# A change to a kernel

A Trainium2 kernel in raw Bass. Each change is traced through the code before it is run; then its result is given, and at the end why.

## The inputs

The reference program's inputs, by name, type and shape:

~~~text
L0_attn_hidden_states: float32 [8, 2048, 256]
L0_attn_w_q: float32 [256, 256]
L0_attn_w_k: float32 [256, 256]
L0_attn_w_v: float32 [256, 256]
L0_attn_w_o: float32 [256, 256]
L0_attn_gate: float32 [1]
L0_attn_memory: float32 [256, 256]
L0_attn_memory_norm: float32 [256]
L0_ffn_W_up: float32 [1024, 256]
L0_ffn_W_down: float32 [256, 1024]
L0_ffn_W_q: float32 [512, 256]
L0_ffn_keys: float32 [4, 64, 2, 64]
L0_ffn_down_embed: float32 [1024, 256]
L0_ffn_up_embed: float32 [1024, 256]
~~~

## The kernel

This version passes the check below. Parts that the changes do not touch are left out, as marked.

~~~python
import concourse.bass as bass
from concourse import mybir
from contextlib import ExitStack
import math
def sandwich_kernel(nc, hidden, w_q, w_k, w_v, w_o, gate, memory, memory_norm,
                    W_up, W_down, W_rq, keys, down_embed, up_embed, out):
    fp32 = mybir.dt.float32
    ALU = mybir.AluOpType
    ACT = mybir.ActivationFunctionType
    AX = mybir.AxisListType
    BATCH, SEQ, D = hidden.shape
    P = 128
    DC = D // P
    DX = D + 2
    TILES = BATCH * SEQ // P
    CHUNKS = SEQ // P
    INNER = W_up.shape[0]
    IC = INNER // P
    HEADS, NKEYS, SIDES, KDIM = keys.shape
    GROUPS = SIDES * HEADS
    EXPERTS = down_embed.shape[0]
    EC = EXPERTS // P
    XIN = EXPERTS // NKEYS
    TOP = 8
# ... lines 25 to 28 left out
    NEAR, WIDE = 2, 2
    FAR = TOP - NEAR
    NCAND = NEAR * TOP + FAR * WIDE
    LN_EPS = 1e-5
    EPS = 1e-6
    SLOTS = 8
    MID_SLOTS = 10
    EPS_COL = math.sqrt(D * LN_EPS)
# ... lines 37 to 39 left out
    LATE = TILES - 2
    TOPS = 3
# ... lines 42 to 47 stand in the diff
    with ctx:
        def sb(name, shape, dt=fp32):
            return ctx.enter_context(nc.sbuf_tensor(name, shape, dt))
        def sem(name):
            return ctx.enter_context(nc.semaphore(name))
# ... lines 53 to 57 left out
        wdownT = sb("wdownT", [P, IC, D])
        ue = sb("ue", [P, EC, D])
# ... lines 60 to 66 left out
        gtmp = sb("gtmp", [P, 4])
        ue_sum = sb("ue_sum", [P, EC])
# ... lines 69 to 81 stand in the diff
        sig = sb("sig", [P, 3, DC, 2, P])
        v_one = sb("v_one", [P, 2, DX])
# ... lines 84 to 91 left out
        cand, best = cand_best[:, :, 0:2 * NCAND], cand_best[:, :, 2 * NCAND:]
        cand_out = cand_best[:, :, NCAND:2 * NCAND]
        neg_max = sb("neg_max", [P, 2, HEADS])
        NC = HEADS * NCAND
        cdif = sb("cdif", [P, HEADS, NCAND + TOP])
        cmask = sb("cmask", [P, HEADS, NCAND])
# ... lines 98 to 107 left out
        xn2_blocks = sb("xn2_blocks", [P, D])
        xn2_way = nc.dram_tensor("xn2_way", [2, D, P], fp32).ap()
# ... lines 110 to 121 stand in the diff
        wup_in = wexp[:, 0:2, :].rearrange("p h n -> p (h n)").rearrange("p (c n) -> p c n", n=D)
        wdown_in = (w_blocks[:, :], g_parts[:, :, :, :].rearrange("p i c t -> p (i c t)"))
        keys_in = (sums[0:NKEYS, :, :, :].rearrange("p h x y -> p (h x y)")[:, 7 * DC * D:7 * DC * D + GROUPS * KDIM]
# ... lines 125 to 132 stand in the diff
        qk_ps = bank[1]
        last_ps = [bank[n].rearrange("p (c n) -> p c n", n=P) for n in (0, 3)]
        mem_ps = bank[2][:, 0:DX]
        ds_ps = banks[:, 1:3, 0:DX]
        den_ps = banks[:, 2:4, D]
        def two_tiles(b):
# ... lines 139 to 144 stand in the diff
        sc_ps = bank[5]
        d_ps = (bank[6], bank[7])
        down = banks[:, 6:8, :].rearrange("p b n -> p (b n)")
        u_ps = (bank[2], bank[1])
# ... lines 149 to 160 left out
        s_const = sem("constants_ready")
        s_set_ps = sem("setup_in_psum")
        s_set_sb = sem("setup_evicted")
# ... lines 164 to 203 left out
        s_cand_mask_ready = sem("cand_mask_ready")
        s_neg_max_ready = sem("neg_max_ready")
# ... lines 206 to 220 left out
        s_hidden_0_ready = sem("hidden_0_ready")
        s_hidden_1_ready = sem("hidden_1_ready")
# ... lines 223 to 228 stand in the diff
        s_x_stored = sem("x_stored")
        s_head_0_sums_ready = sem("head_0_sums_ready")
        s_head_0_prob_ready = sem("head_0_prob_ready")
        s_head_0_selected = sem("head_0_selected")
        s_head_0_weighed = sem("head_0_weighed")
        s_head_0_weights_ready = sem("head_0_weights_ready")
        s_head_1_sums_ready = sem("head_1_sums_ready")
        s_head_1_prob_ready = sem("head_1_prob_ready")
        s_head_1_selected = sem("head_1_selected")
        s_head_1_weighed = sem("head_1_weighed")
        s_head_1_weights_ready = sem("head_1_weights_ready")
        s_head_2_sums_ready = sem("head_2_sums_ready")
        s_head_2_prob_ready = sem("head_2_prob_ready")
        s_head_2_selected = sem("head_2_selected")
        s_head_2_weighed = sem("head_2_weighed")
        s_head_2_weights_ready = sem("head_2_weights_ready")
        s_head_3_sums_ready = sem("head_3_sums_ready")
        s_head_3_prob_ready = sem("head_3_prob_ready")
        s_head_3_selected = sem("head_3_selected")
        s_head_3_weighed = sem("head_3_weighed")
        s_head_3_weights_ready = sem("head_3_weights_ready")
# ... lines 250 to 263 left out
        LN_X, LN_O, LN_M, LN_Y = range(4)
        def wait(eng, s, value, most=None):
            value = value if most is None else min(value, most)
            if value > 0:
                eng.wait_ge(s, value)
        def moved(eng, sems, t, dmas, most=TILES, first=0):
            if first <= t < most:
                eng.wait_ge(sems[t % 2], 16 * dmas * len([u for u in range(first, t + 1) if u % 2 == t % 2]))
        def early(eng, kind, t):
            if (kind, t) in TURN:
                eng.wait_ge(s_early_sb, TURN[kind, t] + 1)
        def loaded(eng, t):
            if t < FIRST_X:
                eng.wait_ge(s_first_x[t], 16)
            else:
# ... lines 279 to 285 stand in the diff
                body([t if 0 <= t < TILES else None for t in range(step, step - STAGES, -1)],
                     STAGES + SLOTS <= step < KEPT)
# ... lines 288 to 301 left out
        def up_done(step):
            return step - 9
        def hidden_at(t):
# ... lines 305 to 312 stand in the diff
            return t % BATCH
        def chunk_of(t):
            return t // BATCH
# ... lines 316 to 321 left out
        def head(x, h):
            return x[:, h, :, :].rearrange("p x y -> p (x y)")
        def per_head(x, width):
            return x.unsqueeze(2).broadcast_to([P, HEADS, width])
# ... lines 326 to 330 left out
        SET_DOWN = SET_DE + len(parts)
        SET_ALL = SET_DOWN + IC // 2
# ... lines 333 to 337 left out
        for n, (dc, half, cols) in enumerate(parts):
# ... lines 339 to 352 left out
        def _(sp):
# ... lines 354 to 380 left out
            def gather(dst, way, s_in):
                for j in range(BLOCKS):
                    sp.dma_start(dst[j * BLOCK:(j + 1) * BLOCK, :, :],
                                 way.rearrange("(i q) (j n) -> j q i n", q=BLOCK, j=BLOCKS)[j]).then_inc(s_in, 16)
            def scatter(way, blocks, s_out):
                for i in range(BLOCKS):
                    sp.dma_start(way.rearrange("(k q) t -> q k t", q=BLOCK)[:, :, i * BLOCK:(i + 1) * BLOCK],
# ... lines 388 to 393 stand in the diff
                scatter(xn1_way[x % 2, :, :], xn1_blocks, s_xn1_blocks_out[x % 2])
            def xn1_in(x):
                moved(sp, s_xn1_blocks_out, x, BLOCKS, TILES, EARLY)
                wait(sp, s_v_in_psum, x + 1 - TURNED)
                turned_in(xn1T[:, :, x % TURNED, :], xn1_way[x % 2, :, :], s_xn1_blocks_in[x % 2])
            def body(t, steady):
# ... lines 400 to 407 left out
                if t[11] is not None:
                    if t[11] < TILES - 1:
                        sp.wait_ge(s_expert_weights_blocks_turned, t[11] + 1)
                        sp.dma_start(w_way[t[11] % 2, :, :], w_blocks[:, :]).then_inc(s_expert_weights_blocks_out[t[11] % 2], 16)
                if t[8] is not None:
                    if EARLY <= t[8] < LATE:
# ... lines 414 to 422 stand in the diff
                        sp.dma_start(sk_way[t[7] % 2, :, :], sk_blocks[:, :]).then_inc(s_sk_blocks_out[t[7] % 2], 16)
                if t[11] is not None:
                    if t[11] < TILES - 1:
                        wait(sp, s_expert_weights_T_ready, t[11])
                        moved(sp, s_expert_weights_blocks_out, t[11], 1)
# ... lines 428 to 441 left out
                        xn1_in(x)
                if x is not None and x + 1 in AHEAD:
                    xn1_out(x + 1)
            pipeline(body)
            sp.wait_ge(s_x_stored, 16 * TILES)
        @block.gpsimd
        def _(pool):
            nc.gpsimd.memset(ident[:, :], 0.0).then_inc(s_const, 1)
            nc.gpsimd.memset(causal[:, :], 1.0).then_inc(s_const, 1)
            nc.gpsimd.memset(minus_half[:, :], -0.5).then_inc(s_const, 1)
            nc.gpsimd.memset(ones_row[:, :], 1.0).then_inc(s_const, 1)
            nc.gpsimd.memset(v_one[:, :, D:DX], 1.0).then_inc(s_const, 1)
# ... lines 454 to 460 stand in the diff
                                    pattern=[[-1, P]], channel_multiplier=1).then_inc(s_const, 1)
            nc.gpsimd.affine_select(out=causal[:, :], in_=causal[:, :], compare_op=ALU.is_ge, fill=0.0, base=0,
                                    pattern=[[1, P]], channel_multiplier=-1).then_inc(s_const, 1)
            nc.gpsimd.affine_select(out=centring[:, :, :], in_=centring[:, :, :], compare_op=ALU.not_equal, fill=1.0 - 1.0 / D,
                                    base=0, pattern=[[P, DC], [-1, D]], channel_multiplier=1).then_inc(s_const, 1)
# ... lines 466 to 478 left out
            def power(n, m):
                return nc.gpsimd.tensor_tensor(rstd[:, n, m:m + 1], var_eps[:, n, m:m + 1], minus_half[:, :], ALU.pow)
            def pairs(x, y):
                for a0, na, nb, at0 in ((0, NEAR, TOP, 0), (NEAR, FAR, WIDE, NEAR * TOP)):
                    yield (slice(at0, at0 + na * nb), nb,
                           x[:, :, a0:a0 + na].unsqueeze(3).broadcast_to([P, HEADS, na, nb]),
                           y[:, :, 0:nb].unsqueeze(2).broadcast_to([P, HEADS, na, nb]))
# ... lines 486 to 491 stand in the diff
                                               scores[:, HEADS + k, :].unsqueeze(1).broadcast_to([P, XIN, NKEYS]),
# ... lines 493 to 498 stand in the diff
                    power(LN_O, t[7] % 2).then_inc(s_mix_rstd, 1)
                if t[9] is not None:
# ... lines 501 to 512 stand in the diff
                    pool.wait_ge(s_cand_prob_ready, t[9] + 1)
                    pool.wait_ge(s_softmax_inverses, t[9] + 1)
                    nc.gpsimd.tensor_tensor(z_last[:, :].rearrange("p (h n) -> p h n", h=HEADS), cprob[:, :, :],
                                            per_head(rz[:, t[9] % 2, :], NCAND), ALU.mult).then_inc(s_last_expert_in_ready, 1)
                if t[7] is not None:
                    pool.wait_ge(s_x_mid_var_eps, t[7] + 1)
                    power(LN_M, t[7] % 2).then_inc(s_x_mid_rstd, 1)
                if t[9] is not None:
                    if t[9] == 0:
# ... lines 522 to 532 stand in the diff
                        for cols, nb, x, y in pairs(top[:, kind, :, :], top[:, 2, :, :]):
                            last = nc.gpsimd.tensor_tensor(candidates(kind, cols, nb), x, y, ALU.add)
                    last.then_inc(s_candidates_ready, 1)
# ... lines 536 to 544 left out
                if t[9] is not None:
                    if t[9] < TILES - 1:
                        pool.wait_ge(s_last_expert_added, t[9] + 1)
                        pool.wait_ge(s_head_2_weights_ready, t[9] + 1)
                        pool.wait_ge(s_head_3_weights_ready, t[9] + 1)
                        pool.wait_ge(s_head_1_weights_ready, t[9] + 1)
                        pool.dma_start(wexp[:, 1::2, :], wexp[:, 0::2, :], accum_op=ALU.add).then_inc(s_head_pairs_summed, 16)
                if t[8] is not None:
                    pool.wait_ge(s_best_ready, t[8] + 1)
# ... lines 554 to 559 stand in the diff
        def _(pe):
            pe.wait_ge(s_const, CONSTS)
# ... lines 562 to 614 left out
            def turn(kind, t, block):
                n = TURN[kind, t]
                wait(pe, s_early_sb, n)
                for c in range(DC):
                    last = nc.tensor.transpose(turn_ps[:, c, :], block(c), ident[:, :])
# ... lines 620 to 623 left out
            turn_weight(SET_WQ)
            turn_weight(SET_WK)
# ... lines 626 to 642 stand in the diff
                    last = nc.tensor.matmul(last_ps[c // 4][:, c % 4, :], prob[:, h, c * P:(c + 1) * P], ident[:, :],
                                            start=(h == 0 and c % 4 == 0), stop=(h > 0 and c % 4 == 3))
                last.then_inc(s_last_ps, 1)
            def y_hidden(t):
                pe.wait_ge(s_hidden_1_ready, hidden_at(t))
# ... lines 648 to 650 left out
            def up(t, half):
                if not paired_up(t):
                    for k in range(4):
                        ic = 4 * half + k
                        last = product(u_ps[half][:, k * P:(k + 1) * P], DC, lambda c: wupT[:, c, ic * P:(ic + 1) * P],
# ... lines 656 to 668 left out
            def body(t, steady):
# ... lines 670 to 736 left out
                if t[13] is not None:
                    if t[13] == 0:
                        pe.wait_ge(s_ue_cent, CENT_UE)
# ... lines 740 to 746 stand in the diff
                    early(pe, 'xn2', t[9])
                    moved(pe, s_xn2_blocks_in, t[9], 1, LATE, EARLY)
                    product(sc_ps[:, :], DC, lambda c: xn2T[:, c, t[9] % TURNED, :], lambda c: route[:, c, :]).then_inc(s_route_scores_in_psum, 1)
# ... lines 750 to 792 left out
                if t[8] is not None:
# ... lines 794 to 796 left out
                    if not steady:
                        wait(pe, s_hidden_0_ready, up_done(t[8] + 8), TILES)
                    if t[8] < KEPT:
                        for c in range(DC):
                            last = nc.tensor.matmul(ds_ps[:, c, :], sk_nat[:, t[8] % 2, :, c], v_one[:, t[8] % 2, :], start=True, stop=True)
                        last.then_inc(s_state_add_in_psum, 1)
# ... lines 803 to 809 stand in the diff
                            y_free(t[12])
                        product(y_bank(t[12]), IC, lambda c: hT[:, t[12] % 4, c, :], lambda c: wdownT[:, c, :], stop=False).then_inc(s_y_hidden_in_psum, 1)
# ... lines 812 to 817 left out
        def _(act):
# ... lines 819 to 844 left out
            def hidden(t, half):
                s_up, s_ready = ((s_up_0_in_psum, s_hidden_0_ready), (s_up_1_in_psum, s_hidden_1_ready))[half]
                act.wait_ge(s_up, t + 1)
                if not paired_up(t):
                    nc.scalar.activation(flat(hT[:, t % 4, 4 * half:4 * half + 4, :]), u_ps[half][:, :], ACT.Silu).then_inc(s_ready, 1)
                else:
                    ic = 4 * (t % 2) + 2 * half
                    wait(act, s_y_hidden_in_psum, pair_of_free(t))
                    nc.scalar.activation(hT[:, pair_of(t):pair_of(t) + 2, ic:ic + 2, :].rearrange("p t i n -> p i t n"),
# ... lines 854 to 859 stand in the diff
                    hidden(u, 0)
                if t[10] is not None:
                    act.wait_ge(s_head_3_weighed, t[10] + 1)
                    if t[10] < TILES - 1:
                        wait(act, s_expert_weights_blocks_turned, t[10])
# ... lines 865 to 868 left out
                if t[12] is not None:
# ... lines 870 to 872 left out
                    if t[12] == TILES - 2:
                        act.wait_ge(s_last_ps, 2)
                        for n in range(2):
                            last = nc.scalar.copy(gT[:, (TILES - 1) % 2, 4 * n:4 * n + 4, :], last_ps[n])
                        last.then_inc(s_expert_weights_T_ready, 1)
                if t[7] is not None:
                    if t[7] == 4:
                        evict(SET_DOWN + 2, SET_ALL)
                    act.wait_ge(s_denominators_inverted, t[7] + 1)
                    nc.scalar.activation(mix[:, 0:D], mem_ps[:, 0:D], ACT.Copy, scale=rden[:, t[7] % 2, 0:1]).then_inc(s_mix_memory_part, 1)
# ... lines 883 to 891 stand in the diff
                                         accum_out=var_eps[:, LN_O, t[7] % 2:t[7] % 2 + 1]).then_inc(s_mix_var_eps, 1)
# ... lines 893 to 897 left out
                    if t[7] == 2:
# ... lines 899 to 910 stand in the diff
                    if t[9] == TILES - 3:
# ... lines 912 to 924 stand in the diff
                        nc.scalar.copy(gT[:, (TILES - 3) % 2, :, :].rearrange("p c (i t) -> p i c t", t=BLOCK), g_parts[:, :, :, :]).then_inc(s_expert_weights_T_ready, 1)
                if t[6] is not None:
# ... lines 927 to 947 left out
                        evict_wvo()
# ... lines 949 to 955 stand in the diff
                    nc.scalar.copy(v_one[:, t[6] % 2, 0:D], v_ps).then_inc(s_v_ready, 1)
# ... lines 957 to 961 left out
                if t[9] is not None:
# ... lines 963 to 975 left out
                    if t[9] == TILES - 1:
                        act.wait_ge(s_head_1_weighed, TILES)
                        nc.scalar.activation(prob[:, 1, :], prob[:, 1, :], ACT.Silu).then_inc(s_head_1_weights_ready, 1)
                    act.wait_ge(s_last_expert_in_ready, t[9] + 1)
                    act.wait_ge(s_last_down_ready, t[9] + 1)
                    nc.scalar.activation(z_last[:, :], z_last[:, :], ACT.Silu, scale=last_down[:, t[9] % 2:t[9] % 2 + 1],
# ... lines 982 to 991 stand in the diff
                        nc.scalar.copy(flat(scores), sc_ps[:, :]).then_inc(s_route_scores_ready, 1)
# ... lines 993 to 996 left out
        def _(dve):
# ... lines 998 to 1023 left out
            def x_eps(x):
                dve.wait_ge(s_x_moments, x + 1)
                nc.vector.tensor_scalar(var_eps[:, LN_X, x % 2:x % 2 + 1], mv[:, LN_X, x % 2, 1:2], LN_EPS, None, ALU.add).then_inc(s_x_var_eps, 1)
            def xn1_made(x):
                normed(xn1[:, :], x_in[:, x % SLOTS, :], LN_X, x % 2).then_inc(s_xn1_ready, 1)
            def xn1_turned(x):
# ... lines 1030 to 1045 stand in the diff
                    dve.wait_ge(s_x_mid_moments, t[8] + 1)
# ... lines 1047 to 1052 stand in the diff
                    if t[7] == PAIRED:
                        dve.wait_ge(s_first_q_exp, 1)
                        sigma(sig[:, q_buffer(PAIRED), :, :, :], first_q_ps, first_q).then_inc(s_first_q, 1)
# ... lines 1056 to 1086 left out
                if t[8] is not None:
                    if EARLY <= t[8] < LATE:
# ... lines 1089 to 1099 stand in the diff
                        xn1_turned(x)
# ... lines 1101 to 1130 left out
                if t[9] is not None and t[9] >= TOPS:
                    dve.wait_ge(s_route_scores_ready, t[9] + 1)
                    for k in range(HEADS):
                        nc.vector.max(top[:, 0, k, :], scores[:, k, 0:XIN])
                        nc.vector.max(top[:, 1, k, :], scores[:, k, XIN:])
                        last = nc.vector.max(top[:, 2, k, :], scores[:, HEADS + k, :])
                    last.then_inc(s_top_keys, 1)
                if t[7] is not None:
# ... lines 1139 to 1142 left out
                    nc.vector.tensor_tensor(at[:, :], at_ps, causal[:, :], ALU.mult).then_inc(s_scores_masked, 1)
                x = ahead(t, 3)
                if x is not None:
                    x_stats(x)
# ... lines 1147 to 1152 stand in the diff
                    nc.vector.tensor_scalar(dens[:, t[7] % 2, :], den_ps, EPS, None, ALU.max).then_inc(s_denominators, 1)
                    dve.wait_ge(s_denominators, t[7] + 1)
                    nc.vector.reciprocal(rden[:, t[7] % 2, :], dens[:, t[7] % 2, :]).then_inc(s_denominators_inverted, 1)
                if t[9] is not None:
                    dve.wait_ge(s_candidates_ready, t[9] + 1)
                    for k in range(HEADS):
                        last = nc.vector.max(best[:, k, :], cand[:, k, :])
# ... lines 1160 to 1178 left out
                if t[9] is not None:
# ... lines 1180 to 1188 left out
                    dve.wait_ge(s_head_1_selected, t[9] + 1)
# ... lines 1190 to 1195 stand in the diff
                            dve.wait_ge(s_early_ps, TURN['xn1', a - 2] + 1)
# ... lines 1197 to 1204 left out
                if t[7] is not None:
                    dve.wait_ge(s_mix_rstd, t[7] + 1)
                    nc.vector.scalar_tensor_tensor(x_mid[:, t[7] % MID_SLOTS, :], mix[:, 0:D], rstd[:, LN_O, t[7] % 2:t[7] % 2 + 1],
                                                   x_in[:, t[7] % SLOTS, :], ALU.mult, ALU.add).then_inc(s_x_mid_ready, 1)
                    if t[7] == 1:
# ... lines 1210 to 1220 stand in the diff
                        dve.wait_ge(s_early_ps, TURN['xn1', x - 1] + 1)
# ... lines 1222 to 1251 left out
~~~

## The check

Each version is built for the chip and then run in the instruction-level simulator with its race detector on. The run must end, and the outputs must be finite and agree with the reference within bounds. A version can fail by a data race, a semaphore race, a deadlock, NaN or inf, wrong values, a read of memory that it has not written, or a refusal by the build. The simulator fills memory that was never written with NaN and refuses most reads of bytes that still belong to an earlier tile.

## Change 1, to the kernel above

~~~diff
--- before.py
+++ after.py
@@ -42,6 +42,9 @@
     PAIRED = 12
     AHEAD = (10, 14)
     TURNED = 4
+    SEVEN = (PAIRED, LATE - 4)
+    HC = IC // 2
+    DH = D // 2
     x_tiles = hidden.rearrange("b (c p) d -> p c b d", p=P)
     out_tiles = out.rearrange("b (c p) d -> p c b d", p=P)
     ctx = ExitStack()
@@ -69,13 +72,14 @@
         zero = sb("zero", [P, HEADS])
         x_in = sb("x_in", [P, SLOTS, D])
         x_mid = sb("x_mid", [P, MID_SLOTS, D])
-        x_out = sb("x_out", [P, D])
+        x_out = sb("x_out", [P, 2, D])
         stats = sb("stats", [P, 4, 2, 6])
         mv = sb("mv", [P, 4, 2, 2])
         var_eps = sb("var_eps", [P, 4, 2])
         rstd = sb("rstd", [P, 4, 2])
         xn1, xn2 = (sb(n, [P, D]) for n in ("xn1", "xn2"))
-        mix, mix_sq, y_sb, y_sq = (sb(n, [P, D + 1]) for n in ("mix", "mix_sq", "y_sb", "y_sq"))
+        mix, mix_sq, y_sq = (sb(n, [P, D + 1]) for n in ("mix", "mix_sq", "y_sq"))
+        y_sb = sb("y_sb", [P, 2, D + 1])
         xn1T = sb("xn1T", [P, DC, TURNED, P])
         xn2T = sb("xn2T", [P, DC, TURNED, P])
         rqk = sb("rqk", [P, 2 * DC, P])
@@ -110,12 +114,15 @@
         w_last = sb("w_last", [P, 2])
         last_down = sb("last_down", [P, 2])
         sums = sb("sums", [P, HEADS, XIN, NKEYS])
-        prob = sb("prob", [P, HEADS, EXPERTS])
+        prob = sums[:, :, :, :].rearrange("p h x y -> p h (x y)")
         picked = sb("picked", [P, 2, EXPERTS])
         wexp = sb("wexp", [P, HEADS, EXPERTS])
         hT = sb("hT", [P, 4, IC, P])
         gT = sb("gT", [P, 2, EC, P])
         g_parts = sb("g_parts", [P, BLOCKS, EC, BLOCK])
+        wdown_mix = sb("wdown_mix", [P, 4, HC, DH])
+        h_mix = sb("h_mix", [P, 2, HC, P])
+        cross = sb("cross", [P, 5, DH])
         wq_in, wk_in, wv_in, wo_in, mem_in, woT, memT = (
             sums[:, :, :, :].rearrange("p h x y -> p (h x y)")[:, n * DC * D:(n + 1) * DC * D].rearrange("p (c n) -> p c n", n=D)
             for n in range(7))
@@ -125,8 +132,8 @@
                    .rearrange("p (h s n) -> p h s n", s=SIDES, n=KDIM))
         keysT = scores[0:KDIM, :, :]
         row_in = hT[0:1, 0, :, :].rearrange("p c n -> p (c n)")[:, 0:1 + D]
-        de_in = prob[:, 0:2, :].rearrange("p h n -> p (h n)").rearrange("p (c n) -> p c n", n=D)
-        wrq_in = prob[0:KDIM, 2:4, :].rearrange("p h n -> p (h n)").rearrange("p (c n) -> p c n", n=D)
+        de_in = gT[:, :, :, :].rearrange("p t c n -> p (t c n)").rearrange("p (c n) -> p c n", n=D)
+        wrq_in = hT[0:KDIM, 2:4, :, :].rearrange("p t c n -> p (t c n)").rearrange("p (c n) -> p c n", n=D)
         banks = ctx.enter_context(nc.psum_tensor("banks", [P, 8, HALF], fp32))
         bank = [banks[:, n, :] for n in range(8)]
         turn_ps = bank[0][:, 0:D].rearrange("p (c n) -> p c n", n=P)
@@ -139,6 +146,7 @@
             return b.rearrange("p (c t n) -> p c t n", t=2, n=P)
         first_q_ps = bank[0]
         first_q = centring[:, :, :].rearrange("p c n -> p (c n)")
+        cross_ps = bank[0].rearrange("p (k n) -> p k n", n=DH)
         at_ps = bank[1][:, 0:P]
         v_ps = bank[3][:, 0:D]
         num_ps = bank[3][:, 0:DX]
@@ -223,6 +231,11 @@
         s_y_hidden_in_psum = sem("y_hidden_in_psum")
         s_y_in_psum = sem("y_in_psum")
         s_y_ready = sem("y_ready")
+        s_wdown_mixed = sem("wdown_mixed")
+        s_h_mixed = sem("h_mixed")
+        s_cross_copied = sem("cross_copied")
+        s_cross_steps = sem("cross_steps")
+        s_pair_y_ready = sem("pair_y_ready")
         s_y_var_eps = sem("y_var_eps")
         s_y_rstd = sem("y_rstd")
         s_x_out_ready = sem("x_out_ready")
@@ -279,7 +292,7 @@
                 eng.wait_ge(s_x_loaded, 16 * (t + 1 - FIRST_X))
         def alone(eng):
             eng.sem_inc(s_passed, 1)
-        STAGES = 15
+        STAGES = 16
         KEPT = TILES - BATCH
         def pipeline(body):
             for step in range(TILES + STAGES - 1):
@@ -305,8 +318,24 @@
             return t // 2 * 2 + 2 if paired_up(t) else t + 1
         def paired_up(t):
             return PAIRED <= t < LATE
+        def seven(t):
+            return t is not None and SEVEN[0] <= t < SEVEN[1]
+        def plain(t):
+            return t is not None and not seven(t)
+        def nth(t):
+            return (t - SEVEN[0]) // 2
         def y_bank(t):
-            return bank[{TILES - 3: 5, TILES - 2: 1, TILES - 1: 2}.get(t, 4)][:, 0:D]
+            first = D * (t % 2) if seven(t) else 0
+            return bank[{TILES - 3: 5, TILES - 2: 1, TILES - 1: 2}.get(t, 4)][:, first:first + D]
+        def y_made(eng, t):
+            if seven(t):
+                eng.wait_ge(s_pair_y_ready, nth(t) + 1)
+            elif t >= 0:
+                eng.wait_ge(s_y_ready, len([u for u in range(t + 1) if plain(u)]))
+        def wdown_quarter(half, side):
+            return lambda c: wdownT[:, HC * half + c, DH * side:DH * (side + 1)]
+        def h_quarter(t, half):
+            return lambda c: hT[:, t % 4, HC * half + c, :]
         def weights(t):
             return prob if t == TILES - 1 else wexp
         def seq_of(t):
@@ -388,6 +417,9 @@
                                  blocks[i * BLOCK:(i + 1) * BLOCK, :].rearrange("q (k t) -> q k t", t=BLOCK)).then_inc(s_out, 16)
             def turned_in(dst, way, s_in):
                 sp.dma_start(dst, way.rearrange("(c p) n -> p c n", p=P)).then_inc(s_in, 16)
+            def x_stored(t):
+                sp.wait_ge(s_x_out_ready, t + 1)
+                sp.dma_start(out_tiles[:, chunk_of(t), seq_of(t), :], x_out[:, t % 2, :]).then_inc(s_x_stored, 16)
             def xn1_out(x):
                 wait(sp, s_xn1_blocks_turned, x + 1 - EARLY)
                 moved(sp, s_xn1_blocks_in, x - 2, 1, TILES, EARLY)
@@ -414,9 +446,10 @@
                         moved(sp, s_xn2_blocks_out, t[8], BLOCKS, LATE, EARLY)
                         wait(sp, s_up_0_in_psum, t[8] - 2)
                         turned_in(xn2T[:, :, t[8] % TURNED, :], xn2_way[t[8] % 2, :, :], s_xn2_blocks_in[t[8] % 2])
-                if t[14] is not None:
-                    sp.wait_ge(s_x_out_ready, t[14] + 1)
-                    sp.dma_start(out_tiles[:, chunk_of(t[14]), seq_of(t[14]), :], x_out[:, :]).then_inc(s_x_stored, 16)
+                if seven(t[15]):
+                    x_stored(t[15])
+                if plain(t[14]):
+                    x_stored(t[14])
                 if t[7] is not None:
                     if EARLY <= t[7] < KEPT:
                         wait(sp, s_sk_blocks_turned, t[7] + 1 - EARLY, KEPT - EARLY)
@@ -454,7 +487,7 @@
             nc.gpsimd.memset(mem_x[:, :, DX - 1:DX], 0.0).then_inc(s_const, 1)
             nc.gpsimd.memset(zero[:, :], 0.0).then_inc(s_const, 1)
             nc.gpsimd.memset(mix[:, D:], EPS_COL).then_inc(s_const, 1)
-            nc.gpsimd.memset(y_sb[:, D:], EPS_COL).then_inc(s_const, 1)
+            nc.gpsimd.memset(y_sb[:, :, D:], EPS_COL).then_inc(s_const, 1)
             nc.gpsimd.memset(centring[:, :, :], -1.0 / D).then_inc(s_const, 1)
             pool.wait_ge(s_const, CONSTS - 3)
             nc.gpsimd.affine_select(out=ident[:, :], in_=ident[:, :], compare_op=ALU.not_equal, fill=1.0, base=0,
@@ -486,6 +519,44 @@
             def candidates(kind, cols, nb):
                 return (cand[:, :, kind * NCAND + cols.start:kind * NCAND + cols.stop]
                         .rearrange("p h (a b) -> p h a b", b=nb))
+            def mix_wdown(step):
+                b11, b12, b21, b22 = (wdownT[:, HC * half:HC * (half + 1), DH * side:DH * (side + 1)]
+                                      for half in range(2) for side in range(2))
+                if step == 0:
+                    pool.wait_ge(s_set_sb, SET_ALL)
+                    nc.gpsimd.tensor_tensor(wdown_mix[:, 0, :, :], b12, b11, ALU.subtract).then_inc(s_wdown_mixed, 1)
+                if step == 1:
+                    pool.wait_ge(s_wdown_mixed, 1)
+                    nc.gpsimd.tensor_tensor(wdown_mix[:, 1, :, :], b22, wdown_mix[:, 0, :, :], ALU.subtract).then_inc(s_wdown_mixed, 1)
+                if step == 2:
+                    nc.gpsimd.tensor_tensor(wdown_mix[:, 2, :, :], b22, b12, ALU.subtract).then_inc(s_wdown_mixed, 1)
+                if step == 3:
+                    pool.wait_ge(s_wdown_mixed, 2)
+                    nc.gpsimd.tensor_tensor(wdown_mix[:, 3, :, :], b21, wdown_mix[:, 1, :, :], ALU.subtract).then_inc(s_wdown_mixed, 1)
+            def h_block(t, half):
+                return hT[:, t % 4, HC * half:HC * (half + 1), :]
+            def mix_h_upper(a):
+                pool.wait_ge(s_hidden_1_ready, a + 1)
+                pool.wait_ge(s_hidden_0_ready, a + 1)
+                wait(pool, s_y_hidden_in_psum, a)
+                nc.gpsimd.tensor_tensor(h_mix[:, 1, :, :], h_block(a, 0), h_block(a + 1, 0), ALU.subtract).then_inc(s_h_mixed, 1)
+            def mix_h_lower(a):
+                pool.wait_ge(s_hidden_1_ready, a + 2)
+                pool.wait_ge(s_hidden_0_ready, a + 2)
+                pool.wait_ge(s_h_mixed, 4 * nth(a) + 1)
+                nc.gpsimd.tensor_tensor(h_block(a + 1, 0), h_block(a + 1, 0), h_block(a + 1, 1), ALU.add).then_inc(s_h_mixed, 1)
+                pool.wait_ge(s_h_mixed, 4 * nth(a) + 2)
+                nc.gpsimd.tensor_tensor(h_mix[:, 0, :, :], h_block(a + 1, 0), h_block(a, 0), ALU.subtract).then_inc(s_h_mixed, 1)
+                pool.wait_ge(s_h_mixed, 4 * nth(a) + 3)
+                pool.wait_ge(s_y_hidden_in_psum, a + 1)
+                nc.gpsimd.tensor_tensor(h_mix[:, 1, :, :], h_block(a, 1), h_mix[:, 0, :, :], ALU.subtract).then_inc(s_h_mixed, 1)
+            def combine_cross(a):
+                pool.wait_ge(s_cross_copied, nth(a) + 1)
+                nc.gpsimd.tensor_tensor(cross[:, 0, :], cross[:, 0, :], cross[:, 1, :], ALU.add).then_inc(s_cross_steps, 1)
+                nc.gpsimd.tensor_tensor(cross[:, 4, :], cross[:, 2, :], cross[:, 3, :], ALU.add).then_inc(s_cross_steps, 1)
+                pool.wait_ge(s_cross_steps, 3 * nth(a) + 2)
+                nc.gpsimd.tensor_tensor(cross[:, 2:5, :], cross[:, 2:5, :], cross[:, 0, :].unsqueeze(1).broadcast_to([P, 3, DH]),
+                                        ALU.add).then_inc(s_cross_steps, 1)
             def key_sums(k):
                 return nc.gpsimd.tensor_tensor(sums[:, k, :, :],
                                                scores[:, k, 0:XIN].unsqueeze(2).broadcast_to([P, XIN, NKEYS]),
@@ -493,6 +564,7 @@
                                                ALU.add)
             def body(t, steady):
                 if t[9] is not None:
+                    wait(pool, s_head_3_weights_ready, t[9])
                     key_sums(3).then_inc(s_head_3_sums_ready, 1)
                 if t[7] is not None:
                     pool.wait_ge(s_mix_var_eps, t[7] + 1)
@@ -501,12 +573,16 @@
                     pool.wait_ge(s_cand_exp_ready, t[9] + 1)
                     pool.wait_ge(s_cand_mask_ready, t[9] + 1)
                     nc.gpsimd.tensor_tensor(cprob[:, :, :], cmask[:, :, :], cdif[:, :, 0:NCAND], ALU.mult).then_inc(s_cand_prob_ready, 1)
+                    wait(pool, s_head_2_weights_ready, t[9])
                     key_sums(2).then_inc(s_head_2_sums_ready, 1)
                 if t[10] is not None:
                     if t[10] < TILES - 1:
                         pool.wait_ge(s_head_pairs_summed, 16 * (t[10] + 1))
                         pool.dma_start(wexp[:, HEADS - 1, :], wexp[:, 1, :], accum_op=ALU.add).then_inc(s_heads_summed, 16)
-                if t[13] is not None:
+                if seven(t[14]):
+                    pool.wait_ge(s_y_var_eps, t[14] + 1)
+                    power(LN_Y, t[14] % 2).then_inc(s_y_rstd, 1)
+                if plain(t[13]):
                     pool.wait_ge(s_y_var_eps, t[13] + 1)
                     power(LN_Y, t[13] % 2).then_inc(s_y_rstd, 1)
                 if t[9] is not None:
@@ -522,11 +598,21 @@
                         centre_ue((0, 1))
                     if t[9] == 1:
                         centre_ue((2, 3))
+                    if 4 <= t[9] < 8:
+                        mix_wdown(t[9] - 4)
+                if seven(t[13]) and t[13] % 2 == 0:
+                    combine_cross(t[13])
+                if seven(t[11]) and t[11] % 2 == 0:
+                    mix_h_upper(t[11])
+                if seven(t[12]) and t[12] % 2 == 0:
+                    mix_h_lower(t[12])
+                if t[9] is not None:
                     pool.wait_ge(s_head_0_weights_ready, t[9] + 1)
                     pool.wait_ge(s_last_expert_weight, t[9] + 1)
                     nc.gpsimd.tensor_tensor(weights(t[9])[:, 0, LAST_IN:], weights(t[9])[:, 0, LAST_IN:], w_last[:, t[9] % 2:t[9] % 2 + 1], ALU.add).then_inc(s_last_expert_added, 1)
                 if t[8] is not None:
                     pool.wait_ge(s_route_scores_ready, t[8] + 1)
+                    wait(pool, s_head_0_weights_ready, t[8])
                     key_sums(0).then_inc(s_head_0_sums_ready, 1)
                     pool.wait_ge(s_top_keys, t[8] + 1)
                     for kind in range(2):
@@ -554,6 +640,7 @@
                     nc.gpsimd.tensor_tensor(cdif[:, :, :], cand_best[:, :, NCAND:], per_head(best[:, :, 0], NCAND + TOP),
                                             ALU.subtract).then_inc(s_differences_ready, 1)
                     nc.gpsimd.tensor_tensor(neg_max[:, t[8] % 2, :], zero[:, :], best[:, :, 0], ALU.subtract).then_inc(s_neg_max_ready, 1)
+                    wait(pool, s_head_1_weights_ready, t[8])
                     key_sums(1).then_inc(s_head_1_sums_ready, 1)
             pipeline(body)
         @block.tensor
@@ -626,17 +713,39 @@
             pe.wait_ge(s_gate_in, 16 * 2)
             nc.tensor.matmul(free_bank(SET_GATE)[:, 0:1 + D], ones_row[:, :], row_in[:, :],
                              start=True, stop=True).then_inc(s_set_ps, 1)
-            def product(out, chunks, lhs, rhs, start=True, stop=True):
+            def product(out, chunks, lhs, rhs, start=True, stop=True, shared=False):
                 for c in range(chunks):
-                    last = nc.tensor.matmul(out, lhs(c), rhs(c), start=(start and c == 0), stop=(stop and c == chunks - 1))
+                    last = nc.tensor.matmul(out, lhs(c), rhs(c), start=(start and c == 0), stop=(stop and c == chunks - 1),
+                                            skip_group_check=shared)
                 return last
+            def seven_products(t):
+                a = t // 2 * 2
+                mixed = [lambda c, k=k: wdown_mix[:, k, c, :] for k in range(4)]
+                h_mixed = [lambda c, k=k: h_mix[:, k, c, :] for k in range(2)]
+                if t == a:
+                    pe.wait_ge(s_hidden_1_ready, a + 2)
+                    pe.wait_ge(s_hidden_0_ready, a + 2)
+                    wait(pe, s_cross_copied, nth(a))
+                    product(cross_ps[:, 1, :], HC, h_quarter(a, 0), wdown_quarter(0, 0))
+                    y_made(pe, a - 1)
+                    product(y_bank(a)[:, 0:DH], HC, h_quarter(a, 1), wdown_quarter(1, 0), stop=False, shared=True)
+                    pe.wait_ge(s_wdown_mixed, 4)
+                    product(y_bank(a + 1)[:, 0:DH], HC, h_quarter(a + 1, 1), mixed[3], start=False, stop=False, shared=True)
+                    pe.wait_ge(s_h_mixed, 4 * nth(a) + 1)
+                    product(cross_ps[:, 3, :], HC, h_mixed[1], mixed[2]).then_inc(s_y_hidden_in_psum, 1)
+                else:
+                    pe.wait_ge(s_h_mixed, 4 * nth(a) + 4)
+                    product(cross_ps[:, 2, :], HC, h_quarter(a + 1, 0), mixed[0])
+                    product(cross_ps[:, 0, :], HC, h_mixed[0], mixed[1])
+                    product(y_bank(a)[:, DH:], HC, h_mixed[1], wdown_quarter(1, 1), start=False, stop=False,
+                            shared=True).then_inc(s_y_hidden_in_psum, 1)
             def y_free(t):
                 if t == TILES - 3:
                     pe.wait_ge(s_route_scores_ready, TILES)
                 elif t == TILES - 2:
                     pe.wait_ge(s_hidden_1_ready, TILES)
                 elif t < TILES - 3:
-                    wait(pe, s_y_ready, t)
+                    y_made(pe, t - 1)
             def add_turned(h, s_ready, value):
                 pe.wait_ge(s_ready, value)
                 for c in range(EC):
@@ -740,7 +849,8 @@
                     if t[13] == TILES - 2:
                         add_turned(3, s_head_3_weights_ready, TILES)
                     pe.wait_ge(s_expert_weights_T_ready, t[13] + 1)
-                    product(y_bank(t[13]), EC, lambda c: gT[:, t[13] % 2, c, :], lambda c: ue[:, c, :], start=False).then_inc(s_y_in_psum, 1)
+                    product(y_bank(t[13]), EC, lambda c: gT[:, t[13] % 2, c, :], lambda c: ue[:, c, :], start=False,
+                            shared=seven(t[13])).then_inc(s_y_in_psum, 1)
                 if t[9] is not None:
                     if t[9] == 0:
                         pe.wait_ge(s_set_sb, SET_DE)
@@ -803,7 +913,9 @@
                 if t[12] is not None:
                     if t[12] == 0:
                         pe.wait_ge(s_set_sb, SET_ALL)
-                    if t[12] < TILES - 1:
+                    if seven(t[12]):
+                        seven_products(t[12])
+                    elif t[12] < TILES - 1:
                         pe.wait_ge(s_hidden_1_ready, hidden_at(t[12]))
                         pe.wait_ge(s_hidden_0_ready, hidden_at(t[12]))
                         if not steady:
@@ -854,6 +966,12 @@
                                          two_tiles(u_ps[half]), ACT.Silu).then_inc(s_ready, 1)
             def pair_of_free(t):
                 return t // 2 * 2 - 2
+            def y_squared(t):
+                y_made(act, t)
+                if t == SEVEN[1]:
+                    act.wait_ge(s_y_var_eps, t)
+                nc.scalar.activation(y_sq[:, :], y_sb[:, t % 2, :], ACT.Square, scale=D ** -0.5,
+                                     accum_out=var_eps[:, LN_Y, t % 2:t % 2 + 1]).then_inc(s_y_var_eps, 1)
             def body(t, steady):
                 u = t[10]
                 if u in range(3, TILES - 2):
@@ -883,9 +1001,6 @@
                 if t[9] is not None:
                     act.wait_ge(s_differences_ready, t[9] + 1)
                     nc.scalar.activation(cdif[:, :, :], cdif[:, :, :], ACT.Exp).then_inc(s_cand_exp_ready, 1)
-                    act.wait_ge(s_head_0_sums_ready, t[9] + 1)
-                    act.wait_ge(s_neg_max_ready, t[9] + 1)
-                    nc.scalar.activation(prob[:, 0, :], head(sums, 0), ACT.Exp, bias=neg_max[:, t[9] % 2, 0:1]).then_inc(s_head_0_prob_ready, 1)
                 if t[7] is not None:
                     act.wait_ge(s_mix_ready, t[7] + 1)
                     nc.scalar.activation(mix_sq[:, :], mix[:, :], ACT.Square, scale=D ** -0.5,
@@ -899,12 +1014,16 @@
                         turned('sk', 2, sk_nat)
                     if t[7] == 3:
                         evict(SET_DOWN + 1, SET_DOWN + 2)
-                if t[13] is not None:
-                    act.wait_ge(s_y_ready, t[13] + 1)
-                    nc.scalar.activation(y_sq[:, :], y_sb[:, :], ACT.Square, scale=D ** -0.5,
-                                         accum_out=var_eps[:, LN_Y, t[13] % 2:t[13] % 2 + 1]).then_inc(s_y_var_eps, 1)
-                if t[9] is not None:
-                    act.wait_ge(s_head_1_sums_ready, t[9] + 1)
+                if t[9] is not None:
+                    act.wait_ge(s_head_0_selected, t[9] + 1)
+                    act.wait_ge(s_neg_max_ready, t[9] + 1)
+                    nc.scalar.activation(prob[:, 0, :], head(sums, 0), ACT.Exp, bias=neg_max[:, t[9] % 2, 0:1]).then_inc(s_head_0_prob_ready, 1)
+                if seven(t[14]):
+                    y_squared(t[14])
+                if plain(t[13]):
+                    y_squared(t[13])
+                if t[9] is not None:
+                    act.wait_ge(s_head_1_selected, t[9] + 1)
                     nc.scalar.activation(prob[:, 1, :], head(sums, 1), ACT.Exp, bias=neg_max[:, t[9] % 2, 1:2]).then_inc(s_head_1_prob_ready, 1)
                     if t[9] == 0:
                         evict(SET_DOWN, SET_DOWN + 1)
@@ -912,13 +1031,17 @@
                         turned('xn2', LATE, xn2T)
                     if t[9] == TILES - 2:
                         turned('xn2', LATE + 1, xn2T)
+                if seven(t[13]) and t[13] % 2 == 0:
+                    act.wait_ge(s_y_hidden_in_psum, t[13] + 2)
+                    wait(act, s_pair_y_ready, nth(t[13]))
+                    nc.scalar.copy(cross[:, 0:4, :], cross_ps).then_inc(s_cross_copied, 1)
                 u = t[9]
                 if u is not None:
                     hidden(u, 1)
                     if u in range(3) or u >= TILES - 2:
                         hidden(u, 0)
                 if t[9] is not None:
-                    act.wait_ge(s_head_3_sums_ready, t[9] + 1)
+                    act.wait_ge(s_head_3_selected, t[9] + 1)
                     nc.scalar.activation(prob[:, 3, :], head(sums, 3), ACT.Exp, bias=neg_max[:, t[9] % 2, 3:4]).then_inc(s_head_3_prob_ready, 1)
                     if t[9] == TILES - 1:
                         moved(act, s_expert_weights_blocks_in, TILES - 3, BLOCKS)
@@ -949,7 +1072,7 @@
                     if t[6] == 1:
                         turned('xn1', 2, xn1T)
                 if t[9] is not None:
-                    act.wait_ge(s_head_2_sums_ready, t[9] + 1)
+                    act.wait_ge(s_head_2_selected, t[9] + 1)
                     nc.scalar.activation(prob[:, 2, :], head(sums, 2), ACT.Exp, bias=neg_max[:, t[9] % 2, 2:3]).then_inc(s_head_2_prob_ready, 1)
                 if t[6] is not None:
                     act.wait_ge(s_v_in_psum, t[6] + 1)
@@ -982,10 +1105,10 @@
                                          accum_out=w_last[:, t[9] % 2:t[9] % 2 + 1]).then_inc(s_last_expert_weight, 1)
                     act.wait_ge(s_head_2_weighed, t[9] + 1)
                     nc.scalar.activation(weights(t[9])[:, 2, :], prob[:, 2, :], ACT.Silu).then_inc(s_head_2_weights_ready, 1)
-                if t[12] is not None:
+                if plain(t[12]):
                     act.wait_ge(s_y_in_psum, t[12] + 1)
-                    wait(act, s_x_out_ready, t[12])
-                    nc.scalar.copy(y_sb[:, 0:D], y_bank(t[12])).then_inc(s_y_ready, 1)
+                    wait(act, s_x_out_ready, t[12] - 1)
+                    nc.scalar.copy(y_sb[:, t[12] % 2, 0:D], y_bank(t[12])).then_inc(s_y_ready, 1)
                 if t[8] is not None:
                     if t[8] not in range(1, 4):
                         act.wait_ge(s_route_scores_in_psum, t[8] + 1)
@@ -1030,16 +1153,15 @@
                 dve.wait_ge(s_xn1_ready, x + 1)
                 moved(dve, s_xn1_blocks_out, x - 1, BLOCKS, TILES, EARLY)
                 nc.vector.transpose(turned_chunks(xn1_blocks), blocks(xn1[:, :])).then_inc(s_xn1_blocks_turned, 1)
+            def x_made(t):
+                wait(dve, s_x_stored, 16 * (t - 1))
+                dve.wait_ge(s_y_rstd, t + 1)
+                nc.vector.scalar_tensor_tensor(x_out[:, t % 2, :], y_sb[:, t % 2, 0:D], rstd[:, LN_Y, t % 2:t % 2 + 1], x_mid[:, t % MID_SLOTS, :],
+                                               ALU.mult, ALU.add).then_inc(s_x_out_ready, 1)
             def body(t, steady):
                 if t[8] is not None:
                     dve.wait_ge(s_x_mid_ready, t[8] + 1)
                     nc.vector.bn_stats(stats[:, LN_M, t[8] % 2, :], x_mid[:, t[8] % MID_SLOTS, :]).then_inc(s_x_mid_stats, 1)
-                if t[10] is not None:
-                    dve.wait_ge(s_head_3_sums_ready, t[10] + 1)
-                    if not steady:
-                        dve.wait_ge(s_head_1_weighed, t[10] + 1)
-                    nc.vector.scalar_tensor_tensor(picked[:, 1, :], head(sums, 3), best[:, 3, TOP - 1:TOP], down,
-                                                   ALU.is_ge, ALU.mult).then_inc(s_head_3_selected, 1)
                 if t[8] is not None:
                     dve.wait_ge(s_x_mid_stats, t[8] + 1)
                     nc.vector.bn_aggr(mv[:, LN_M, t[8] % 2, :], stats[:, LN_M, t[8] % 2, :]).then_inc(s_x_mid_moments, 1)
@@ -1047,6 +1169,8 @@
                     nc.vector.tensor_scalar(var_eps[:, LN_M, t[8] % 2:t[8] % 2 + 1], mv[:, LN_M, t[8] % 2, 1:2], LN_EPS, None, ALU.add).then_inc(s_x_mid_var_eps, 1)
                 if t[10] is not None:
                     dve.wait_ge(s_head_2_sums_ready, t[10] + 1)
+                    if not steady:
+                        dve.wait_ge(s_head_0_weighed, t[10] + 1)
                     nc.vector.scalar_tensor_tensor(picked[:, 0, :], head(sums, 2), best[:, 2, TOP - 1:TOP], down,
                                                    ALU.is_ge, ALU.mult).then_inc(s_head_2_selected, 1)
                 if t[7] is not None:
@@ -1089,11 +1213,10 @@
                         moved(dve, s_xn2_blocks_out, t[8] - 1, BLOCKS, LATE, EARLY)
                         dve.wait_ge(s_xn2_ready, t[8] + 1)
                         nc.vector.transpose(turned_chunks(xn2_blocks), blocks(xn2[:, :])).then_inc(s_xn2_blocks_turned, 1)
-                if t[14] is not None:
-                    wait(dve, s_x_stored, 16 * t[14])
-                    dve.wait_ge(s_y_rstd, t[14] + 1)
-                    nc.vector.scalar_tensor_tensor(x_out[:, :], y_sb[:, 0:D], rstd[:, LN_Y, t[14] % 2:t[14] % 2 + 1], x_mid[:, t[14] % MID_SLOTS, :],
-                                                   ALU.mult, ALU.add).then_inc(s_x_out_ready, 1)
+                if seven(t[15]):
+                    x_made(t[15])
+                if plain(t[14]):
+                    x_made(t[14])
                 x = ahead(t, 5)
                 if x is not None:
                     if x >= EARLY:
@@ -1147,6 +1270,13 @@
                 x = ahead(t, 4)
                 if x is not None and x + 1 not in AHEAD:
                     x_eps(x)
+                if seven(t[14]) and t[14] % 2 == 0:
+                    dve.wait_ge(s_y_in_psum, t[14] + 2)
+                    dve.wait_ge(s_x_out_ready, t[14])
+                    dve.wait_ge(s_cross_steps, 3 * nth(t[14]) + 3)
+                    nc.vector.tensor_tensor(y_sb[:, :, 0:D], bank[4].rearrange("p (t n) -> p t n", n=D),
+                                            cross[:, 1:5, :].rearrange("p k n -> p (k n)").rearrange("p (t n) -> p t n", n=D),
+                                            ALU.add).then_inc(s_pair_y_ready, 1)
                 if t[7] is not None:
                     dve.wait_ge(s_mem_in_psum, t[7] + 1)
                     dve.wait_ge(s_num_in_psum, t[7] + 1)
@@ -1190,6 +1320,7 @@
                     dve.wait_ge(s_softmax_inverses, t[9] + 1)
                     nc.vector.scalar_tensor_tensor(prob[:, 1, :], picked[:, 1, :], rz[:, t[9] % 2, 1:2], prob[:, 1, :],
                                                    ALU.mult, ALU.mult).then_inc(s_head_1_weighed, 1)
+                    nc.vector.tensor_tensor(cmask[:, :, :], cand_out, per_head(best[:, :, TOP - 1], NCAND), ALU.is_ge).then_inc(s_cand_mask_ready, 1)
                 for lead, a in enumerate(AHEAD):
                     if t[3 - lead] == a:
                         if a - 1 <= EARLY:
@@ -1210,11 +1341,14 @@
                         dve.wait_ge(s_ue_in, 16)
                         nc.vector.reduce_sum(ue_sum[:, :], ue[:, :, :], axis=AX.X).then_inc(s_ue_cent, 1)
                 if t[9] is not None:
+                    dve.wait_ge(s_head_3_sums_ready, t[9] + 1)
+                    dve.wait_ge(s_head_1_weighed, t[9] + 1)
+                    nc.vector.scalar_tensor_tensor(picked[:, 1, :], head(sums, 3), best[:, 3, TOP - 1:TOP], down,
+                                                   ALU.is_ge, ALU.mult).then_inc(s_head_3_selected, 1)
                     dve.wait_ge(s_head_0_selected, t[9] + 1)
                     dve.wait_ge(s_head_0_prob_ready, t[9] + 1)
                     nc.vector.scalar_tensor_tensor(prob[:, 0, :], picked[:, 0, :], rz[:, t[9] % 2, 0:1], prob[:, 0, :],
                                                    ALU.mult, ALU.mult).then_inc(s_head_0_weighed, 1)
-                    nc.vector.tensor_tensor(cmask[:, :, :], cand_out, per_head(best[:, :, TOP - 1], NCAND), ALU.is_ge).then_inc(s_cand_mask_ready, 1)
                 x = ahead(t, 4)
                 if x is not None and x + 1 not in AHEAD:
                     if 1 <= x <= EARLY:
~~~

### Trace

1. The hunks, in order.
- SEVEN, HC and DH are new. `x_out` and `y_sb` gain two slots. `prob` becomes a view of `sums`. `wdown_mix`, `h_mix` and `cross` are new SBUF. `de_in` moves to `gT` and `wrq_in` to `hT[.., 2:4]`. `cross_ps` is bank 0.
- Five semaphores are added. STAGES goes from 15 to 16. Helpers `seven`, `plain`, `nth` and `y_made` are added, and `y_bank` gives odd seven tiles columns D:2D of bank 4.
- SP: `x_stored(t)` stores from slot t%2, at t[15] for seven tiles and at t[14] for others.
- Pool: `mix_wdown`, `mix_h_upper`, `mix_h_lower`, `combine_cross`, and `weights_ready` waits before each `key_sums`.
- PE: `seven_products`, and `shared` on the expert product.
- ACT: the Exps wait on `selected`; `cross` is copied; `y_sb` gets slots.
- DVE: head 3 is selected at t[9]; the mask moves up; `x_made` waits `16 * (t - 1)`; the pair sum is added.

2. Shapes. `bank[4]` split into (t n) with n=D needs 2D=512, so D=256, DH=128, and IC=8 gives HC=4. `cross_ps` is 4×128=512 columns, one bank. `de_in` needs 8×256=2048 elements and `gT` has 2×8×128=2048. `wrq_in` has 2×8×128=2048. All fit. The new Pool operands are all SBUF, legal for that engine.

3. Is the seven-product algebra right? Let A11, A12 be the halves of tile a, and A21, A22 those of a+1. `wdown_mix` holds T1=B12-B11, T2=B22-T1, T3=B22-B12 and B21-T2. `h_mix[1]` is first A11-A21; later `h_mix[0]`=A21+A22-A11 and `h_mix[1]`=A12-`h_mix[0]`. `cross` slots 0..3 are P6, P1, P5, P7. `combine_cross` leaves P1, U2+P5, U2+P7 and U2+P5+P7 in slots 1..4. Bank 4 holds P2, P3, -P4 and nothing in the four quarters. The sums are C11, C12, C21 and C22. The values close.

4. Do the written-bits of bank 4 survive? The P2 product is the only `start=True` for the pair and clears the bank. At step a+13 the expert product for tile a accumulates on 0:128 and overwrites 128:256, whose bits are clear. The t[12] block follows in the same PE body, so P3 is then added. Tile a+1 behaves alike at step a+14, with no P3. The Trainium skill (PSUM) states that a matmul without the first flag overwrites where the bit is clear, so this closes. In bank 0 each of the four groups finishes before the next starts.

5. Is `h_mix[1]` overwritten while PE reads it? S3 is read by the last matmul group of t=a, which increments `s_y_hidden_in_psum` to a+1. `mix_h_lower` waits `a + 1` before writing S4. The next pair's upper mix waits `a`, which the previous P3 raised. The in-place A21+A22 waits on `4 * nth(a) + 1`. Closed. Hidden counts: for a=12 the upper mix waits 13, which in paired mode covers chunks 0..3 of both tiles; the lower waits 14.

6. Does a pair lock up? For a=14, PE at step 26 waits `s_pair_y_ready` 1. DVE produces that at step 26 after `s_y_in_psum` 14, which PE's earlier t[13]=13 block gives, and `s_cross_steps` 3, made by Pool at step 25. ACT's cross copy for a waits y_hidden a+2 from PE's last block of step a+13, and stands before `hidden(u, 1)`. Whether PE needs that hidden tile earlier in that step depends on left-out lines 670 to 736 and 750 to 792. Nothing printed closes a cycle.

7. `prob` over `sums`. Each Exp waits `s_head_k_selected` of its own tile, so the selection read is over. Each `key_sums(k)` waits for `s_head_k_weights_ready` of the previous tile, so the Silu read is over. For the last tile `weights` is `prob`, and no later key_sums exists. ACT's head 2 Exp waits for a selection that DVE makes at t[10], one step later. DVE reaches it through x_mid waits fed by Pool and by earlier ACT work, so no printed cycle follows.

8. The change back to plain tiles. With TILES taken as 32 (SEVEN ends at 26), ACT copies y for tile 26 at step 38 and waits `s_x_out_ready` 25. DVE makes tile 24 at step 39 from `s_y_rstd` 25, which Pool gives at step 38. t[7] is None at step 39. `y_squared(26)` comes after `y_squared(25)`, and its slot reuse is held by the chain through x_out 25. The stores run 24, then 25, 26, in order. Closed.

9. The doubled `x_out`. Before, DVE waited `16 * t`, so every earlier store had ended before tile t was made, and only one store was ever in flight. Now:
`wait(dve, s_x_stored, 16 * (t - 1))`
`sp.dma_start(out_tiles[...], x_out[:, t % 2, :]).then_inc(s_x_stored, 16)`
The write of slot t%2 must follow store t-2. Which increments can meet the wait?

10. First trips by hand. x_made(0) waits nothing and x_out_ready becomes 1; SP issues store 0. x_made(1) waits `16 * 0`, which `wait` drops; x_out_ready becomes 2 and SP issues store 1. `x_stored` itself does not wait for store 0: it waits only on `s_x_out_ready`. x_made(2) waits 16. Stores 0 and 1 each add 16 to the one `s_x_stored`. If both are in flight, eight increments from each can make 16 while store 0 is still reading `x_out[:, 0, :]`.

11. Does SP queue order save it? The Trainium skill (DMA: Bandwidth & Descriptors) says that completion is not FIFO per issuing engine, and that two DMAs in flight on one semaphore let a wait for 16·(k+1) pass before DMA k is done. It asks for one semaphore per slot. Does another chain force store 0 to end before store 1 is issued? The only waits on `s_x_stored` are this one and the final `16 * TILES` on SP; y copies wait on `s_x_out_ready`, which says nothing of the store. The store's DRAM output has no other reader printed. The suspicion stays open.

12. A middle trip, t=11: the wait is 160, meaning stores 0..9. x_made(10) waited 144, so only 0..8 are surely done when store 10 is issued. If stores 9 and 10 overlap, their increments can mix. The fault repeats on plain and seven tiles alike. The other two-slot ways in the code use a semaphore per parity through `moved`; this one does not.

13. Bank 0 late use: the last cross copy is at step 37, while the `xn2` turn for LATE waits only `s_early_sb` in its printed lines. Its ordering behind the copy rests on left-out PE and DVE lines, so it is only a possible risk.

14. Weighing. The algebra, PSUM bits and `prob` alias close. The shared store counter with two DMAs outstanding is present on every schedule from tile 2 on, long before any seven pair at step 24. Its consequence, an overwrite of a slot still being stored, stems from the ambiguous wait. The forecast is a semaphore race at `s_x_stored`; the bank 0 turn and an unseen cycle rank below it.

Verdict before the run: it fails with a semaphore race (chance of passing: 23 in 100).

### Result

The version failed with a semaphore race.

~~~text
SemaphoreRace: SP (I-4623) increments semaphore 199:x_stored from 1984 to 2000 and is not ordered after DVE (I-38565)'s wait for it >= 1984, which can be met by SP (I-4615) (incremented it to 1984) and also by this update: on hardware the wait may pass after either.
~~~

## Trying a fix

Steps 10 to 12 found it. DVE's 1984 is 16 * 124, the wait of `x_made(125)`; I-4615 is store 123, and I-4623, store 124, raises 1984 to 2000. SP must observe store t-1 before issuing store t; that needs no extra semaphore and keeps both slots.

~~~diff
--- before.py
+++ after.py
@@ -420,4 +420,5 @@
             def x_stored(t):
                 sp.wait_ge(s_x_out_ready, t + 1)
+                wait(sp, s_x_stored, 16 * t)
                 sp.dma_start(out_tiles[:, chunk_of(t), seq_of(t), :], x_out[:, t % 2, :]).then_inc(s_x_stored, 16)
             def xn1_out(x):
~~~

Store t is now issued only after 16 * t, so its increments follow all those that DVE's wait for the same count can use. The awaited store is already issued and needs nothing further from SP, so no cycle is added, and the final count stays 16 * TILES. The two slots remain. The main risk is a later fault in left-out lines, such as the bank 0 ordering, that this race hid. Chance of passing: 82 in 100.

The patched version passed the check.

The pass confirms that ordering store t after store t-1 removes the reported race; the patched version was not run on a chip. "SP must observe store t-1 before issuing store t" is too strong: a semaphore per slot also suffices. The patch cures the fault with more order than needed. It gives up the overlap of two stores, while DVE may still fill one slot during the other's store.

## Why change 1 failed

An increment that a wait did not count is safe when ordered after the wait or after the increments that the wait counted. The failing version gives store 124 neither order against `x_made(125)`. The Trainium skill (DMA: Bandwidth & Descriptors) gives the reason: engines finish independently.

The earlier `16 * t` kept one store in flight. On a chip. The failing wait could let a slot be overwritten while still being read (not run).

The trace in hindsight. The forecast was right, by the real cause: steps 9 to 11 decide it.

Step 12 is false in "so only 0..8 are surely done". SP waits for later DMAs of its queue between two stores (`moved(sp, s_xn2_blocks_out, ...)`), so store 9 may be assured too.

Step 8's "With TILES taken as 32" is a false value: `x_made(125)` exists, so TILES is at least 126. Its closing still holds, because tile TILES - 6 is at t[13] at step TILES + 7, where t[7] would be TILES, hence None. Step 13's "the last cross copy is at step 37" rests on the same false value: the last seven pair starts at tile TILES - 8, so that copy is at step TILES + 5.

Step 12's "The fault repeats on plain and seven tiles alike" and step 14's "on every schedule from tile 2 on" are not shown. The printed `moved(sp, s_xn2_blocks_out, ...)` wait and left-out SP lines stand between the early stores, and the message names only the trip at t = 125.

Steps 6 and 13 rested on left-out lines. The patched version keeps those lines and passes in the simulator, so no cycle or bank 0 fault showed there.

To carry over. When a DMA source buffer goes from one slot to two and its wait is relaxed by one transfer, check whether two stores in flight still count on one semaphore; give each slot its own, or issue each store only after the one before it has completed.
